# A change to a kernel

A Trainium2 kernel in raw Bass. Each change is traced through the code before it is run; then its result is given, and at the end why.

## The inputs

From the reference program:

~~~python
kernel_name = 'mk_seq_postln_d2_jaxref_r8_f2ff0c'
~~~

The reference program's inputs, by name, type and shape:

~~~text
L0_attn_x: float32 [2, 1024, 128]
L0_attn_Wq: float32 [128, 128]
L0_attn_bq: float32 [128]
L0_attn_Wk: float32 [128, 128]
L0_attn_bk: float32 [128]
L0_attn_Wv: float32 [128, 128]
L0_attn_bv: float32 [128]
L0_attn_Wo: float32 [128, 128]
L0_attn_bo: float32 [128]
L0_ffn_Wr: float32 [128, 8]
L0_ffn_br: float32 [8]
L0_ffn_W1: float32 [8, 128, 256]
L0_ffn_b1: float32 [8, 256]
L0_ffn_W2: float32 [8, 256, 128]
L0_ffn_b2: float32 [8, 128]
L1_attn_q_a: float32 [16, 128, 64]
L1_attn_q_b: float32 [16, 64, 8]
L1_attn_k_a: float32 [16, 128, 64]
L1_attn_k_b: float32 [16, 64, 8]
L1_attn_v_w: float32 [128, 128]
L1_attn_v_b: float32 [128]
L1_attn_o_w: float32 [128, 128]
L1_attn_o_b: float32 [128]
L1_ffn_q_w: float32 [128, 128]
L1_ffn_q_b: float32 [128]
L1_ffn_k_w: float32 [128, 64]
L1_ffn_k_b: float32 [64]
L1_ffn_v_w: float32 [128, 64]
L1_ffn_v_b: float32 [64]
L1_ffn_o_w: float32 [128, 128]
L1_ffn_o_b: float32 [128]
L1_ffn_router_w: float32 [128, 8]
L1_ffn_router_b: float32 [8]
L1_ffn_w1: float32 [8, 128, 256]
L1_ffn_b1: float32 [8, 256]
L1_ffn_w2: float32 [8, 256, 128]
L1_ffn_b2: float32 [8, 128]
~~~

## The kernel

This version passes the check below. Parts that the changes do not touch are left out, as marked.

~~~python
from contextlib import ExitStack
from itertools import accumulate
import concourse.bass as bass
from concourse import mybir
ALU = mybir.AluOpType
ACT = mybir.ActivationFunctionType
AX = mybir.AxisListType
F32 = mybir.dt.float32
BF16 = mybir.dt.bfloat16
U32 = mybir.dt.uint32
I32 = mybir.dt.int32
P = 128
B, S, D = 2, 1024, 128
T = B * S
NT = T // P
TB = S // P
H = 16
NH = B * H
E = 8
F = 2 * D
FB = F // P
CH = 512
NCH = T // CH
TPC = CH // P
CB = NCH // B
UNITS = NCH * E
BY_SEQUENCE = ((0, 1), (2, 3))
PARTS = 3
RING = 4
QUERY_ROWS = 61
AHEAD = 2
FOURS = [range(h, h + 4) for h in range(0, H, 4)]
Q = 32
LOWEST = -3.0e38
LN_EPS = 1e-5
RANK = 64
MIX = 0.3
class Attention:
    def __init__(self, layer, head_dim, scale_dim, causal):
        self.layer = layer
        self.hd = head_dim
        self.width = H * head_dim
        self.rows = PARTS * PARTS * head_dim
        self.dv = head_dim + 1
        self.groups = (3, 3, 3, 3, 2, 2) if causal else (4, 4, 4, 4)
        self.scale = float(scale_dim) ** -0.5
        self.causal = causal
        if causal:
            diagonal = [[(i, i, 1) for i in range(4 * c, 4 * c + 4)] for c in range(2)]
            self.by_query = diagonal + [
                [(7, 0, 4)], [(7, 4, 3), (1, 0, 1)], [(6, 0, 4)], [(6, 4, 2), (2, 0, 2)],
                [(5, 0, 4)], [(5, 4, 1), (3, 0, 3)], [(4, 0, 4)]]
            self.maxima = 3
            self.by_key = [
                [(i, i, 1, 3) for i in range(4)], [(0, 4, 4, 0)], [(1, 4, 4, 1)], [(2, 4, 4, 2)],
                [(1, 2, 2, 3), (5, 6, 2, 0)],
                [(4, 4, 1, 1), (5, 5, 1, 2), (6, 6, 1, 2), (7, 7, 1, 2)], [(3, 4, 4, 0)],
                [(0, 1, 3, 3), (2, 3, 1, 3)], [(4, 5, 3, 1), (6, 7, 1, 2)]]
            self.masked = (0, 5)
            self.batches = [range(0, 5), range(5, 9)]
            self.pv_order = [
                [(1, 0), (2, 0), (3, 0), (4, 0), (0, 0), (4, 1), (0, 1), (0, 2), (0, 3)],
                [(6, 0), (8, 0), (7, 0), (8, 1), (5, 1), (5, 0), (7, 1), (5, 2), (5, 3)]]
            self.adds = 3
        else:
            self.by_query = [[(i, 4 * c, 4)] for i in range(TB) for c in range(2)]
            self.maxima = 2
            self.by_key = [[(j, 4 * half, 4, 2 * half + j % 2)] for two in range(0, TB, 2) for half in range(2)
                           for j in range(two, two + 2)]
            self.masked = ()
            self.batches = [range(c, c + 4) for c in range(0, 16, 4)]
            self.pv_order = [[(c, 0) for c in batch] for batch in self.batches]
            self.adds = 1
        self.chunks = len(self.by_key)
    def query_diagonal(self, c):
        return self.causal and c < 2
ATTENTIONS = [Attention(0, 8, 8, True), Attention(1, 8, 8, True), Attention(2, 4, 4, False)]
class Head:
    def __init__(self, g):
        self.g = g
        self.a = ATTENTIONS[g // NH]
        self.n = g % NH
        self.b, self.h = self.n // H, self.n % H
        self.slot = g % RING
        ends = list(accumulate(self.a.groups))
        group = sum(self.h >= end for end in ends)
        self.at_in_group = self.h - ends[group] + self.a.groups[group]
        self.first_of_group = self.at_in_group == 0
        self.ends_group = self.h == ends[group] - 1
        self.v_slot = self.at_in_group + 3 * (group % 2) if self.a.causal else self.slot
        if self.a.causal:
            self.place = g % RING
            self.data_rows = [slice(0, 36), slice(64, 100)]
            self.query_rows = slice(0, P // 2 + QUERY_ROWS)
            self.key_rows = slice(0, P)
            self.max_row = P // 2 + QUERY_ROWS
        else:
            half = self.n // 2 % 2
            self.place = self.n % 2 + 2 * (self.n // 4 % 2)
            self.data_rows = [slice(64 * half, 64 * half + 36)]
            self.query_rows = slice(64 * half, 64 * half + QUERY_ROWS)
            self.key_rows = slice(64 * half, 64 * half + 64)
            self.max_row = 64 * half + QUERY_ROWS
    def batch_of(self, c):
        return next(k for k, batch in enumerate(self.a.batches) if c in batch)
    def probs_place(self, c):
        return c if self.a.causal else c % 8
HEADS = [Head(g) for g in range(3 * NH)]
RUNS = (range(0, NH), range(NH, 3 * NH))
CHUNKS = [sum(hd.a.chunks for hd in HEADS[:g]) for g in range(3 * NH + 1)]
BATCHES = [sum(len(hd.a.batches) for hd in HEADS[:g]) for g in range(3 * NH + 1)]
GROUP = [sum(hd.ends_group for hd in HEADS[:g]) for g in range(3 * NH + 1)]
GROUPS = [[hd for hd in HEADS if GROUP[hd.g] == i] for i in range(GROUP[-1])]
V_BEFORE = {hd.g: max((o.g for o in HEADS[:hd.g] if o.a.causal == hd.a.causal and o.v_slot == hd.v_slot), default=None)
            for hd in HEADS}
ADDS = [sum(heads[0].a.adds for heads in GROUPS[:i]) for i in range(len(GROUPS) + 1)]
def pv_before(g, c):
    if not HEADS[g].a.causal and c >= 8:
        return BATCHES[g] + (c - 8) // 4 + 1
    if g == 0:
        return 0
    if HEADS[g - 1].a.causal:
        return BATCHES[g - 1] + HEADS[g - 1].batch_of(c) + 1
    return BATCHES[g - 1] + (c + 8) // 4 + 1
def queries_upto(run, g, c):
    if g + AHEAD >= run.stop:
        return CHUNKS[run.stop]
    there, here = HEADS[g + AHEAD].a.chunks, HEADS[g].a.chunks
    return CHUNKS[g + AHEAD] + -(-(c + 1) * there // here)
FIRST_LATE = UNITS - 5
def is_late(f, m):
    return f == 0 and m >= FIRST_LATE
def early_scores(m, half):
    at = 2 * (2 * (m - FIRST_LATE) + half)
    first, upto = CHUNKS[NH], CHUNKS[NH + AHEAD] + 1
    return range(min(first + at, upto), min(first + at + 2, upto))
def query_chunk(i):
    g = next(g for g in range(3 * NH) if i < CHUNKS[g + 1])
    return g, i - CHUNKS[g]
def at_head(g, k):
    return (0, g, k) if g < NH else (2, g, k)
def at_unit(f, m, half):
    return (1 + 2 * f, m, half)
PLACES = ([at_head(g, k) for g in RUNS[0] for k in range(2)]
# ... lines 145 to 147 left out
BETWEEN = {place: [] for place in PLACES}
def later(place, by):
    return PLACES[PLACES.index(place) + by]
def put(place, *steps):
    BETWEEN[place].extend(steps)
def put_attention_out(L, b, place, at=range(10)):
    c0, c1 = BY_SEQUENCE[b]
    k = 2 * L + 1
    at = [later(place, i) for i in at]
# ... lines 157 to 170 left out
def put_routing(f, b, place, at=range(9)):
    c0, c1 = BY_SEQUENCE[b]
    for i, step in zip(at, (("logits", f, b), ("route_top", f, b), ("route_exp", f, b), ("route_weights", f, b),
                            ("route_gate", f, b), ("gateT", f, c0), ("gateT", f, c1), ("gb", f, c0), ("gb", f, c1))):
        put(later(place, i), step)
def put_qkv(L, c, place, offsets=range(4)):
    i = item(L, c, 0)
    def at(n):
        return later(place, offsets[n])
    put(at(0), ("qk", i))
    put(at(1), ("qk", i + 1), ("second", i))
    put(at(2), ("v", L, c), ("second", i + 1))
    put(at(3), ("third", i), ("third", i + 1))
    return at(3)
def item(L, c, w):
    return 2 * NCH + 2 * NCH * (L - 1) + 2 * c + w
def item_of(i):
    return 1 + (i - 2 * NCH) // (2 * NCH), i // 2 % NCH, i % 2
def put_stores(L, b, g, at_once, first=0):
    left = [("store", L, b, four, p) for four in range(first, len(FOURS)) for p in range(PARTS)]
    while left:
        n = at_once.pop(0) if at_once else 1
        put(at_head(g, 0), *left[:n])
        left, g = left[n:], g + 1
    return g
def put_norm(k, chunks, place, every=1):
    for c in chunks:
        put(place, ("stats", k, c))
    put(later(place, every), ("root", k, tuple(chunks)))
    for c in chunks:
        put(later(place, 2 * every), ("norm", k, c))
    return later(place, 3 * every)
# ... lines 203 to 208 left out
def put_next_qkv(c, place):
    place = put_norm(2, (c,), place)
    put(place, ("xT", 2, c))
    return put_qkv(1, c, later(place, 1))
# ... lines 213 to 221 left out
place = put_attention_out(1, 0, at_head(49, 1))
put_qkv(2, 0, place)
place = put_qkv(2, 1, later(place, 3))
put_stores(2, 0, later(place, 1)[1] + 1, [2, 1])
place = put_attention_out(1, 1, at_head(65, 1), (0, 1, 4, 5, 7, 8, 10, 12, 13, 16))
put_qkv(2, 2, place, (0, 1, 4, 6))
place = put_qkv(2, 3, place, (5, 8, 9, 11))
# ... lines 229 to 234 left out
THROUGH_BANK = [step for place in PLACES for step in BETWEEN[place]
                if step[0] in ("aT", "proj", "mla", "xT", "logits", "gateT", "gb", "qk", "v")]
TAKEN = {step: i + 1 for i, step in enumerate(THROUGH_BANK)}
ROOTS = [step for place in PLACES for step in BETWEEN[place] if step[0] == "root"]
NORMS = [step for place in PLACES for step in BETWEEN[place] if step[0] == "norm"]
ROOT_OF = {(step[1], c): i + 1 for i, step in enumerate(ROOTS) for c in step[2]}
NORM_OF = {step[1:]: i + 1 for i, step in enumerate(NORMS)}
STATS = [step for place in PLACES for step in BETWEEN[place] if step[0] == "stats"]
STATS_OF = {step[1:]: i + 1 for i, step in enumerate(STATS)}
assert all(len([step for step in BETWEEN[place] if step in TAKEN]) <= 1 for place in PLACES)
THIRDS = [step for place in PLACES for step in BETWEEN[place] if step[0] == "third"]
BIASES = [step for place in PLACES for step in BETWEEN[place] if step[0] == "bias"]
BIAS_OF = {step[1:]: i + 1 for i, step in enumerate(BIASES)}
assert [step[1] for step in THIRDS] == list(range(2 * NCH, 6 * NCH))
def build(nc, inp, out):
    ctx = ExitStack()
    with ctx:
        def sb(name, shape, dt=F32):
            return ctx.enter_context(nc.sbuf_tensor(name, shape, dt))
        sems = {}
        def sem(name):
            if name not in sems:
                sems[name] = ctx.enter_context(nc.semaphore(name))
            return sems[name]
        qk_dram = [nc.dram_tensor(f"qk_parts_{a.layer}", (B, 2, a.width, PARTS * PARTS, S), BF16, kind="Internal").ap()
# ... lines 260 to 262 left out
        x_plus = sb("x_plus", [P, NT, D])
        acc = sb("acc", [P, NT, D])
        parts = [sb("q_parts", [P, PARTS, T], BF16), sb("k_parts", [P, PARTS, T], BF16)]
        rest = sb("rest", [P, 4, CH])
        qk = sb("qk", [P, RING, 2, S], BF16)
        v_all = [sb("v8", [P, NH, TB, 9]), sb("v4", [P, NH, TB, 5])]
        v_heads = [sb("v_head8", [P, 6, TB, Q]), sb("v_head4", [P, RING, TB, Q])]
        probs = sb("probs", [P, 9, CH])
        sums = sb("sums", [P, 2, CH])
        by_quarter = sb("by_quarter", [P, 2, 4, 4, 27])
        pairs = sb("pairs", [P, 4, 27])
        total = sb("total", [P, 2, TB, 27])
        tile_max = sb("tile_max", [P, RING, TB, 3])
        neg_max = sb("neg_max", [P, RING, TB])
        neg_rest = sb("neg_rest", [P, 2, TB])
        neg_parts = sb("neg_parts", [P, RING, PARTS, TB], BF16)
        neg_rows = sb("neg_rows", [PARTS * TB, RING, P], BF16)
        den_inv = sb("den_inv", [P, 2, TB, 4])
        a_tok = sb("a_tok", [P, NT, D])
        aT = sb("aT", [P, T])
        hidden = probs[:, 0:4, :].rearrange("p (m f) c -> p m f c", f=FB)
        stats = sb("stats", [P, NT, 6])
        mean_var = sb("mean_var", [P, NT, 2])
        rstd = sb("rstd", [P, NT])
        shift = sb("shift", [P, NT])
        minus_half = sb("minus_half", [P, NT])
        logits = sb("logits", [P, NT, E])
        top = sb("top", [P, NT, E])
        top_at = sb("top_at", [P, NT, E], U32)
        top_f = sb("top_f", [P, NT, 2])
        small = sb("small", [P, 6, NT])
        pick = sb("pick", [P, 2, NT, E])
        gate = sb("gate", [P, NT, E])
        gateT = aT[0:E, :]
        iota_i = sb("iota_i", [P, E], I32)
        iota = sb("iota", [P, E])
        ident = sb("ident", [P, P])
        ident16 = sb("ident16", [P, P], BF16)
        mask16 = sb("mask16", [P, 4, P], BF16)
        w_sb = {n: sb("sb_" + n, list(ap.shape)) for n, (ap, _) in inp.items()
                if n not in ("x", "q_aT", "k_aT", "k_b")}
        w_sb["q_aT"] = acc[0:RANK]
        w_sb["k_aT"] = acc[RANK:P]
        w_sb["k_b"] = sb("sb_k_b", [P, H, D // H])[RANK:P]
        w_eff = [sb("wq_eff", [P, D]), sb("wk_eff", [P, D])]
        bank = [ctx.enter_context(nc.psum_tensor(f"bank{i}", [P, CH], F32)) for i in range(8)]
        S1 = [bank[0], bank[1], bank[6]]
        S2 = [bank[2], bank[3], bank[5]]
        SUM = bank[4]
        def hid_bank(f, m, fb):
            return bank[2 + fb] if is_late(f, m) else bank[2 * (m % 2) + fb]
        def y_bank(f, m):
            return (bank[5], bank[4])[m % 2] if is_late(f, m) else (bank[5], bank[6])[m % 2]
        SHARED = bank[7]
        FIRST = [bank[2], bank[3], bank[6], bank[7]]
        neg_ps = SHARED[0:PARTS * TB, 0:P // 2].bitcast(BF16)
        def v_head_of(a):
            return v_heads[0 if a.hd == 8 else 1]
        def v_of(a):
            return v_all[0 if a.hd == 8 else 1]
        groups = {}
        for n, (ap, g) in inp.items():
            if n != "x":
                route = n[:3] in ("wr_", "br_", "b2_")
                of_layer = {"bq0": "bias0", "bk0": "bias0", "bv0": "bias0", "woT0": "out0", "bo0": "out0"}
                groups.setdefault("route" + n[3:] if route else of_layer.get(n, g), []).append(n)
        def pieces(n):
            into, of = w_sb[n][:], inp[n][0]
            if len(of.shape) < 3 or of.shape[1] * of.shape[2] <= P or n in groups["low_rank"]:
                return [(into, of)]
            step = of.shape[1] // 4
            return [(into[:, i:i + step], of[:, i:i + step]) for i in range(0, of.shape[1], step)]
        def loaded(eng, g):
            eng.wait_ge(sem(f"loaded_{g}"), 16 * sum(len(pieces(n)) for n in groups[g]))
        def ge(eng, name, value):
            if value > 0:
                eng.wait_ge(sem(name), value)
        def taken(eng, *step):
            eng.wait_ge(sem("taken"), TAKEN[step])
        def full(eng, step):
            eng.wait_ge(sem("shared_full"), TAKEN[step])
        def qkv_weights(a):
            if a.layer == 0:
                return w_sb["wqT0"][:], w_sb["wkT0"][:], w_sb["wvT0"][:], w_sb["bv0"], w_sb["bq0"], w_sb["bk0"]
            if a.layer == 1:
                return w_eff[0][:], w_eff[1][:], w_sb["wvT1"][:], w_sb["bv1"], None, None
            return w_sb["wq2"][:], w_sb["wk2"][:], w_sb["wv2"][:], w_sb["bv2"], w_sb["bq2"], w_sb["bk2"]
        def qk_loaded(hd):
            wide = min(hd.g // RING + 1, 2 * NH // RING)
            return 16 * (2 * wide + hd.g // RING + 1 - wide)
        def tokens(c):
            return slice(CH * c, CH * (c + 1))
        def tiles(c):
            return slice(TPC * c, TPC * (c + 1))
        def of_sequence(b):
            return slice(TB * b, TB * (b + 1))
        def at_place_before(run, g, k):
            here = at_head(g, k)
            return None if here == at_head(run.start, 0) else later(here, -1)
        def bcast(ap):
            return ap.unsqueeze(2).to_broadcast([P, TB, E])
        LAST_TILES = [slice(NT - TPC, NT - 2), slice(NT - 2, NT)]
        LAST_Y = [bank[6], SUM]
# ... lines 366 to 368 left out
        def _(sp):
            def load(g):
                return [(g, into, of) for n in groups[g] for into, of in pieces(n)]
            def load_weight(g, into, of):
                sp.dma_start(into, of).then_inc(sem(f"loaded_{g}"), 16)
# ... lines 374 to 389 left out
            def load_head(g):
# ... lines 391 to 396 left out
                elif hd.n < 2 * RING:
                    sp.wait_ge(sem("scores_k"), CHUNKS[2 * NH - RING + hd.place + 1])
                else:
                    sp.wait_ge(sem("scores_k"), CHUNKS[g - 2 * RING + 1])
                each = a.hd // len(hd.data_rows)
                for i, into in enumerate(hd.data_rows):
                    first = a.hd * h + each * i
                    rows = qk_dram[a.layer][b, :, first:first + each].rearrange("w d r t -> (d r) w t")
                    sp.dma_start(qk[into, hd.place], rows).then_inc(sem(f"qk_in{hd.slot}"), 16)
            def load_max(g):
                hd = HEADS[g]
                sp.wait_ge(sem("neg_rows"), g + 1)
                sp.dma_start(qk[hd.max_row:hd.max_row + PARTS, hd.place, 0, :].rearrange("p (t q) -> p t q", q=P),
                             neg_rows[:, hd.slot, :]).then_inc(sem(f"max_in{hd.slot}"), 16)
            def between(place):
                for kind, *which in BETWEEN[place]:
                    if kind == "store":
                        store_part(*which)
            def head(run, g):
                hd = HEADS[g]
                if g + AHEAD + 1 < run.stop:
                    load_head(g + AHEAD + 1)
                if g + 1 < run.stop:
                    load_max(g + 1)
                for k in range(len(hd.a.batches)):
                    between(at_head(g, k))
            def load_x(c):
                sp.dma_start(x[:, tiles(c), :], inp["x"][0].rearrange("(t p) d -> p t d", p=P)[:, tiles(c), :]
                             ).then_inc(sem(f"loaded_x{c}"), 16)
# ... lines 426 to 461 left out
            def store_out(these):
                sp.dma_start(out.rearrange("(t p) d -> p t d", p=P)[:, these, :], x[:, these, :]
                             ).then_inc(sem("stored"), 16)
# ... lines 465 to 472 left out
        def _(pool):
            made = [0]
            linked = [0]
            def link(ins):
                linked[0] += 1
                ins.then_inc(sem("gpsimd_chain"), 1)
                pool.wait_ge(sem("gpsimd_chain"), linked[0])
            def constant(ins):
                made[0] += 1
                ins.then_inc(sem("constants"), 1)
            nc.gpsimd.memset(ident[:], 0.0).then_inc(sem("identity"), 1)
            pool.wait_ge(sem("identity"), 1)
            nc.gpsimd.affine_select(out=ident[:], in_=ident[:], compare_op=ALU.not_equal, fill=1.0, base=0,
                                    pattern=[[-1, P]], channel_multiplier=1).then_inc(sem("identity"), 1)
            constant(nc.gpsimd.memset(ident16[:], 0.0))
            constant(nc.gpsimd.memset(mask16[:], 0.0))
            pool.wait_ge(sem("constants"), made[0])
            constant(nc.gpsimd.affine_select(out=ident16[:], in_=ident16[:], compare_op=ALU.not_equal, fill=1.0, base=0,
                                             pattern=[[-1, P]], channel_multiplier=1))
            constant(nc.gpsimd.affine_select(out=mask16[:], in_=mask16[:], compare_op=ALU.is_ge, fill=LOWEST, base=0,
                                             pattern=[[0, 4], [-1, P]], channel_multiplier=1))
            constant(nc.gpsimd.memset(tile_max[:], LOWEST))
            constant(nc.gpsimd.memset(minus_half[:], -0.5))
            constant(nc.gpsimd.memset(qk[:, :, 0, :], 0.0))
            for v in v_all:
                constant(nc.gpsimd.memset(v[:, :, :, 0:1], 1.0))
            for v in v_heads:
                constant(nc.gpsimd.memset(v[:], 0.0))
            constant(nc.gpsimd.iota(iota_i[:], pattern=[[1, E]], base=0, channel_multiplier=0))
            pool.wait_ge(sem("constants"), made[0])
            constant(nc.gpsimd.tensor_copy(iota[:], iota_i[:]))
            pool.wait_ge(sem("constants"), made[0])
            assert made[0] == CONSTANTS
            def third(i, L, w, t):
                wd = ATTENTIONS[L].width
                pool.wait_ge(sem("part2"), i + 1)
                return nc.gpsimd.tensor_tensor(parts[w][0:wd, 2, t], rest[0:wd, i % 4, :], parts[w][0:wd, 1, t],
                                               ALU.subtract)
            def between(place):
                for kind, *which in BETWEEN[place]:
                    if kind == "bias":
                        L, c = which
                        if L == 0:
                            loaded(pool, "out0")
                            pool.wait_ge(sem(f"loaded_x{c}"), 16)
                        else:
                            loaded(pool, "attn1")
                            pool.wait_ge(sem("normed"), NORM_OF[(2, c)])
                        nc.gpsimd.tensor_tensor(x_plus[:, tiles(c), :], x[:, tiles(c), :],
                                                w_sb[f"bo{L}"][:].unsqueeze(1).to_broadcast([P, TPC, D]), ALU.add
                                                ).then_inc(sem("biased"), 1)
                    if kind == "third":
                        L, c, w = item_of(which[0])
                        third(which[0], L, w, tokens(c)).then_inc(sem("part3"), 1)
                    if kind == "root":
                        k, chunks = which
                        group = slice(TPC * chunks[0], TPC * (chunks[-1] + 1))
                        pool.wait_ge(sem("var"), STATS_OF[(k, chunks[-1])])
                        link(nc.gpsimd.tensor_scalar(rstd[:, group], mean_var[:, group, 1], LN_EPS, None, ALU.add))
                        link(nc.gpsimd.tensor_tensor(rstd[:, group], rstd[:, group], minus_half[:, group], ALU.pow))
                        link(nc.gpsimd.tensor_tensor(shift[:, group], mean_var[:, group, 0], rstd[:, group], ALU.mult))
# ... lines 534 to 537 left out
            def route_gate(f, b):
                s = of_sequence(b)
                pool.wait_ge(sem("route_weights"), B * f + b + 1)
                for i in range(2):
                    link(nc.gpsimd.tensor_tensor(pick[:, i, s], pick[:, i, s], bcast(small[:, 1 + i, s]), ALU.mult))
                nc.gpsimd.tensor_tensor(gate[:, s], pick[:, 0, s], pick[:, 1, s], ALU.add).then_inc(sem("gate"), 1)
            def take_v(g):
                hd = HEADS[g]
                a = hd.a
                if V_BEFORE[g] is not None:
                    pool.wait_ge(sem("pv"), BATCHES[V_BEFORE[g] + 1])
                if a.layer == 0 and hd.n == 0:
                    pool.wait_ge(sem("v_first"), NCH)
                if a.layer > 0 and hd.h == 0:
                    taken(pool, "v", a.layer, BY_SEQUENCE[hd.b][-1])
                at = a.dv * hd.at_in_group
                nc.gpsimd.tensor_copy(v_head_of(a)[:, hd.v_slot, :, at:at + a.dv], v_of(a)[:, hd.n, :, :]
                                      ).then_inc(sem("v_head"), 1)
            def split_max(g):
                slot = g % RING
                whole_m, rest_m = neg_max[:, slot, :], neg_rest[:, slot % 2, :]
                ge(pool, "neg_ps", g - RING + 1)
                pool.wait_ge(sem("neg_max"), g + 1)
                nc.gpsimd.tensor_copy(neg_parts[:, slot, 0, :], whole_m).then_inc(sem("neg_parts"), 1)
                pool.wait_ge(sem("neg_parts"), 4 * g + 1)
                nc.gpsimd.tensor_tensor(rest_m, whole_m, neg_parts[:, slot, 0, :], ALU.subtract
                                        ).then_inc(sem("neg_parts"), 1)
                pool.wait_ge(sem("neg_parts"), 4 * g + 2)
                nc.gpsimd.tensor_copy(neg_parts[:, slot, 1, :], rest_m).then_inc(sem("neg_parts"), 1)
                pool.wait_ge(sem("neg_parts"), 4 * g + 3)
                nc.gpsimd.tensor_tensor(neg_parts[:, slot, 2, :], rest_m, neg_parts[:, slot, 1, :], ALU.subtract
                                        ).then_inc(sem("neg_parts"), 1)
            def add_quarters(i):
# ... lines 571 to 575 left out
                if not a.causal:
                    nc.gpsimd.tensor_tensor(
                        total[:, i % 2, :, 0:wide].rearrange("p (half t) d -> p t half d", half=2),
                        q[:, :, 0:4:2, :], q[:, :, 1:4:2, :], ALU.add).then_inc(sem("total"), 1)
                    return
                ge(pool, "total", ADDS[i])
                nc.gpsimd.tensor_tensor(pairs[:, :, 0:wide], q[:, :, 0, :], q[:, :, 1, :], ALU.add).then_inc(sem("total"), 1)
                pool.wait_ge(sem("total"), ADDS[i] + 1)
                nc.gpsimd.tensor_tensor(total[:, i % 2, 4:8, 0:wide], pairs[:, :, 0:wide], q[:, :, 2, :], ALU.add
                                        ).then_inc(sem("total"), 1)
                nc.gpsimd.tensor_copy(total[:, i % 2, 0:4, 0:wide], q[:, :, 3, :]).then_inc(sem("total"), 1)
            def mask(g, which):
                c = HEADS[g].a.masked[which]
                p = probs[:, HEADS[g].probs_place(c), :].rearrange("p (t q) -> p t q", q=P)
                pool.wait_ge(sem("probs"), CHUNKS[g] + c + 1)
                nc.gpsimd.affine_select(out=p, in_=p, compare_op=ALU.is_ge, fill=0.0, base=0,
                                        pattern=[[0, 4], [1, P]], channel_multiplier=-1).then_inc(sem("masked"), 1)
            def head(run, g):
                hd = HEADS[g]
# ... lines 595 to 628 left out
        def _(act):
            def transposed_first(chunks):
                for c in chunks:
                    act.wait_ge(sem("xT_ps"), c + 1)
                    nc.scalar.activation(xT[:, tokens(c)], bank[c % 2][:], ACT.Copy).then_inc(sem("xT_first"), 1)
            def second(i, L, w, t):
                wd = ATTENTIONS[L].width
                if L == 0:
                    act.wait_ge(sem("rest"), i + 1)
                else:
                    taken(act, "qk", i)
                nc.scalar.activation(parts[w][0:wd, 1, t], rest[0:wd, i % 4, :], ACT.Copy).then_inc(sem("part2"), 1)
            def bias_of(L, w):
                bias = qkv_weights(ATTENTIONS[L])[4 + w]
                return {} if bias is None else {"bias": bias[0:ATTENTIONS[L].width, :]}
            def part1_first(m):
                b, w, c = items_first[m]
                act.wait_ge(sem("qk_ps"), m + 1)
                nc.scalar.activation(parts[w][:, 0, tokens(CB * b + c)], FIRST[m % 4][:], ACT.Identity, **bias_of(0, w)
                                     ).then_inc(sem("part1"), 1)
            def second_first(m):
                b, w, c = items_first[m]
                second(m, 0, w, tokens(CB * b + c))
# ... lines 652 to 717 left out
            def rows(g):
                act.wait_ge(sem("neg_ps"), g + 1)
                ge(act, f"max_in{g % RING}", 16 * (g // RING))
                nc.scalar.activation(neg_rows[:, g % RING, :], neg_ps, ACT.Copy).then_inc(sem("neg_rows"), 1)
            def take_sums(i):
                act.wait_ge(sem("pv"), BATCHES[GROUPS[i][-1].g + 1])
                ge(act, "out", i - 1)
                nc.scalar.activation(sums[:, i % 2, :], SUM[:], ACT.Copy).then_inc(sem("sums"), 1)
            def take_out(i):
                wide = GROUPS[i][0].a.dv * len(GROUPS[i])
                act.wait_ge(sem("out"), i + 1)
                ge(act, "total", ADDS[max(i - 1, 0)])
                nc.scalar.activation(by_quarter[:, i % 2, :, :, 0:wide],
                                     SHARED[:].rearrange("p (t g c) -> p t g c", t=4, g=4)[:, :, :, 0:wide],
                                     ACT.Copy).then_inc(sem("by_quarter"), 1)
            def head(run, g):
                hd = HEADS[g]
                group_done = g > run.start and HEADS[g - 1].ends_group
                for k, batch in enumerate(hd.a.batches):
                    for c in batch:
# ... lines 738 to 740 left out
                        nc.scalar.activation(probs[:, hd.probs_place(c), :], S2[i % len(S2)][:], ACT.Exp,
                                             scale=hd.a.scale).then_inc(sem("probs"), 1)
                        before = at_place_before(run, g, k)
                        if c == batch[2] and before is not None:
# ... lines 745 to 752 left out
                def hid(m):
                    at = UNITS * f + m
                    act.wait_ge(sem("hid_ps"), at + 1)
                    if m >= 2:
                        act.wait_ge(sem("y_ps"), at - 1)
                    for fb in range(FB):
                        e = m % E
                        nc.scalar.activation(hidden[:, m % 2, fb, :], hid_bank(f, m, fb)[:],
                                             ACT.Relu if f == 0 else ACT.Gelu,
                                             bias=w_sb[f"b1_{f}"][:, FB * e + fb:FB * e + fb + 1]
                                             ).then_inc(sem("hid"), 1)
# ... lines 764 to 781 left out
        def _(dve):
            linked = [0]
            def link(ins):
                linked[0] += 1
                ins.then_inc(sem("vector_chain"), 1)
                dve.wait_ge(sem("vector_chain"), linked[0])
            def v_out(a, c, ps):
                bv = qkv_weights(a)[3]
                for t in range(TPC):
                    tile = TPC * c + t
                    ins = nc.vector.tensor_tensor(
                        v_of(a)[:, H * (tile // TB):H * (tile // TB + 1), tile % TB, 1:a.dv],
                        ps[:, P * t:P * t + a.width].rearrange("p (h d) -> p h d", h=H),
                        bv[:].rearrange("p (h d) -> p h d", h=H), ALU.add)
                return ins
            def second_rest(i, L, w, t, ps):
                wd = ATTENTIONS[L].width
                bias = qkv_weights(ATTENTIONS[L])[4 + w]
                dve.wait_ge(sem("part1"), i + 1)
                if L > 0:
                    ge(dve, "part3", i - 3 - 2 * NCH)
                elif i >= 4:
                    dve.wait_ge(sem(("third_q", "third_k")[w]), i % 2 + 1)
                if bias is None:
                    return nc.vector.tensor_tensor(rest[0:wd, i % 4, :], ps[0:wd, :], parts[w][0:wd, 0, t], ALU.subtract)
                return nc.vector.scalar_tensor_tensor(rest[0:wd, i % 4, :], ps[0:wd, :], bias[0:wd, 0:1],
                                                      parts[w][0:wd, 0, t], ALU.add, ALU.subtract)
            def qkv_first():
                def rest_first(m):
                    b, w, c = items_first[m]
                    second_rest(m, 0, w, tokens(CB * b + c), FIRST[m % 4]).then_inc(sem("rest"), 1)
                def third_first(m):
                    b, w, c = items_first[m]
                    t = tokens(CB * b + c)
                    dve.wait_ge(sem("part2"), m + 1)
                    nc.vector.tensor_tensor(parts[w][:, 2, t], rest[:, m % 4, :], parts[w][:, 1, t], ALU.subtract
                                            ).then_inc(sem("third_q"), 1)
# ... lines 819 to 825 left out
                    rest_first(m + 3)
                    for cv in BY_SEQUENCE[b]:
                        dve.wait_ge(sem("v_ps"), cv + 1)
                        v_out(ATTENTIONS[0], cv, bank[4 + cv % 2]).then_inc(sem("v_first"), 1)
            def find_max(i):
                g, c = query_chunk(i)
                hd = HEADS[g]
                a = hd.a
                s1 = S1[i % len(S1)]
                dve.wait_ge(sem("scores_q"), i + 1)
                if c == 0:
                    ge(dve, "neg_max", g - RING + 1)
                if a.query_diagonal(c):
                    ins = nc.vector.tensor_reduce(tile_max[:, hd.slot, 4 * c:4 * c + 4, 0],
                                                  s1[:].rearrange("p (t k) -> p t k", k=P), AX.X, ALU.max)
                else:
                    at = 0
                    for t, first, count in a.by_query[c]:
                        which = (1 if a.causal else 0) + first // 4
                        ins = nc.vector.tensor_reduce(tile_max[:, hd.slot, t, which:which + 1],
                                                      s1[:, at:at + P * count], AX.X, ALU.max)
                        at += P * count
                ins.then_inc(sem("max_taken"), 1)
                if c == a.chunks - 1:
                    dve.wait_ge(sem("max_taken"), CHUNKS[g + 1])
                    ge(dve, "neg_parts", 4 * (g - RING + 1))
                    nc.vector.tensor_reduce(neg_max[:, hd.slot, :], tile_max[:, hd.slot, :, 0:a.maxima], AX.X, ALU.max,
                                            negate=True).then_inc(sem("neg_max"), 1)
            def normalise(i):
                first = GROUPS[i][0]
                a, G, h = first.a, len(GROUPS[i]), first.h
                o = total[:, i % 2, :, 0:G * a.dv].rearrange("p t (g d) -> p t g d", g=G)
                dve.wait_ge(sem("total"), ADDS[i + 1])
                nc.vector.reciprocal(den_inv[:, i % 2, :, 0:G], o[:, :, :, 0]).then_inc(sem("normalised"), 1)
                dve.wait_ge(sem("normalised"), 2 * i + 1)
                nc.vector.tensor_tensor(
                    a_tok[:, of_sequence(first.b), a.hd * h:a.hd * (h + G)].rearrange("p t (g d) -> p t g d", g=G),
                    o[:, :, :, 1:a.dv], den_inv[:, i % 2, :, 0:G].unsqueeze(3).to_broadcast([P, TB, G, a.hd]),
                    ALU.mult).then_inc(sem("normalised"), 1)
            def head(run, g, found):
                hd = HEADS[g]
                for k, batch in enumerate(hd.a.batches):
                    for c in batch:
# ... lines 869 to 872 left out
                        before = at_place_before(run, g, k)
                        if c == batch[2] and before is not None:
                            between(before)
                        if c == batch[3] and before is not None:
                            rests(before)
                    if k == 0 and g - 2 >= run.start and HEADS[g - 2].ends_group:
                        normalise(GROUP[g - 2])
                return found
            def layer_sum(k, c):
                t = tiles(c)
                f = k // 2 - 1
                dve.wait_ge(sem("y_taken"), UNITS * f + E * (c + 1))
                xt = x[:, t, :].rearrange("p t d -> p (t d)")
                xp = x_plus[:, t, :].rearrange("p t d -> p (t d)")
                if f == 0:
                    link(nc.vector.tensor_tensor(x_plus[:, t, :], x[:, t, :], acc[:, t, :], ALU.add))
                else:
                    link(nc.vector.scalar_tensor_tensor(xp, acc[:, t, :].rearrange("p t d -> p (t d)"), MIX, xt,
                                                        ALU.mult, ALU.add))
                    link(nc.vector.tensor_tensor(xp, xp, xt, ALU.add))
            def statistics(k, c):
                for t in range(TPC * c, TPC * (c + 1)):
                    ins = nc.vector.bn_stats(stats[:, t, :], x_plus[:, t, :])
                link(ins)
                for t in range(TPC * c, TPC * (c + 1)):
                    ins = nc.vector.bn_aggr(mean_var[:, t, :], stats[:, t, :])
                ins.then_inc(sem("var"), 1)
            def top_two(b):
                for t in range(TB * b, TB * (b + 1)):
                    ins = nc.vector.max(top[:, t, :], logits[:, t, :])
                link(ins)
                for t in range(TB * b, TB * (b + 1)):
                    ins = nc.vector.max_index(top_at[:, t, :], top[:, t, :], logits[:, t, :])
                link(ins)
            def route_first(f, b):
                s = of_sequence(b)
                nc.vector.tensor_tensor(logits[:, s, :], SHARED[:, 0:TB * E].rearrange("p (t e) -> p t e", e=E),
                                        w_sb[f"br_{f}"][:].unsqueeze(1).to_broadcast([P, TB, E]), ALU.add
                                        ).then_inc(sem("taken"), 1)
                taken(dve, "logits", f, b)
                if f == 1:
                    tmp = small[:, 3, s]
                    link(nc.vector.tensor_reduce(tmp, logits[:, s, :], AX.X, ALU.max))
                    nc.vector.tensor_tensor(logits[:, s, :], logits[:, s, :], bcast(tmp), ALU.subtract
                                            ).then_inc(sem("route_in"), 1)
            def route_top(f, b):
                s = of_sequence(b)
                if f == 0:
                    top_two(b)
                    nc.vector.tensor_tensor(small[:, 0, s], top[:, s, 1], top[:, s, 0], ALU.subtract
                                            ).then_inc(sem("route_in"), 1)
            def picked(s):
                link(nc.vector.tensor_copy(top_f[:, s, :], top_at[:, s, 0:2]))
                for i in range(2):
                    ins = nc.vector.tensor_tensor(pick[:, i, s], iota[:].unsqueeze(1).to_broadcast([P, TB, E]),
                                                  bcast(top_f[:, s, i]), ALU.is_equal)
                link(ins)
# ... lines 930 to 949 left out
            def between(place):
                for step in BETWEEN[place]:
                    kind, *which = step
                    if kind == "proj":
# ... lines 954 to 957 left out
                        nc.vector.tensor_tensor(x_plus[:, t, :], SHARED[:].rearrange("p (t d) -> p t d", d=D),
                                                x_plus[:, t, :], ALU.add).then_inc(sem("taken"), 1)
                    if kind == "stats":
                        k, c = which
# ... lines 962 to 980 left out
            def rests(place):
                for kind, *which in BETWEEN[place]:
                    if kind == "qk":
                        L, c, w = item_of(which[0])
                        second_rest(which[0], L, w, tokens(c), SHARED).then_inc(sem("taken"), 1)
# ... lines 986 to 1011 left out
            def last_units():
# ... lines 1013 to 1045 left out
                for i, two in enumerate(LAST_TILES):
# ... lines 1047 to 1050 left out
                    ins.then_inc(sem("last_normed"), 1)
            nc.vector.memset(qk[:, :, 1, :], 1.0).then_inc(sem("ones"), 1)
            loaded(dve, "bias0")
            qkv_first()
# ... lines 1055 to 1067 left out
        def _(pe):
            mm = nc.tensor.matmul
            tenant = ["", 0]
            def move_in(name, value):
                ge(pe, *tenant)
                tenant[:] = [name, value]
            def transpose_first(chunks):
                for c in chunks:
                    pe.wait_ge(sem(f"loaded_x{c}"), 16)
                    if c >= 2:
                        pe.wait_ge(sem("xT_first"), c - 1)
                    for t in range(TPC):
                        ins = nc.tensor.transpose(bank[c % 2][:, P * t:P * (t + 1)], x[:, TPC * c + t, :], ident[:])
                    ins.then_inc(sem("xT_ps"), 1)
            def values(a, c, ps):
                wv = qkv_weights(a)[2]
                for t in range(TPC):
                    tile = TPC * c + t
                    ins = mm(ps[:, P * t:P * t + a.width], xT[:, P * tile:P * (tile + 1)], wv, start=True, stop=True)
                return ins
            def qkv_first():
                def transposed_upto(b):
                    pe.wait_ge(sem("xT_first"), (b + 1) * CB)
                def queries_and_keys(b):
                    for m in range(4 * b, 4 * b + 4):
                        _, w, c = items_first[m]
                        ge(pe, "rest", m - 3)
                        mm(FIRST[m % 4][:], qkv_weights(ATTENTIONS[0])[w], xT[:, tokens(CB * b + c)],
                           start=True, stop=True).then_inc(sem("qk_ps"), 1)
                def values_first(b):
                    for cv in BY_SEQUENCE[b]:
                        ge(pe, "v_first", cv - 1)
                        values(ATTENTIONS[0], cv, bank[4 + cv % 2]).then_inc(sem("v_ps"), 1)
# ... lines 1101 to 1110 left out
            def effective_weights():
                loaded(pe, "low_rank")
                for h in range(H):
                    for w, (a_n, b_n) in enumerate((("q_aT", "q_b"), ("k_aT", "k_b"))):
                        ins = mm(bank[w][:, 8 * h:8 * h + 8], w_sb[a_n][:, h, :], w_sb[b_n][:, h, :],
                                 start=True, stop=True)
                        if h == H - 1:
                            ins.then_inc(sem(("eff_q", "eff_k")[w]), 1)
            def scores_by_query(i):
                g, c = query_chunk(i)
                hd = HEADS[g]
                a = hd.a
                s1 = S1[i % len(S1)]
                if c == 0:
                    pe.wait_ge(sem(f"qk_in{hd.slot}"), qk_loaded(hd))
                ge(pe, "max_taken", i + 1 - len(S1))
                first = True
                if a.query_diagonal(c):
                    mm(s1[:], ident16[:], mask16[:].rearrange("p t k -> p (t k)"), start=True, stop=False,
                       skip_group_check=True)
                    first = False
                at = 0
                for t, k0, count in a.by_query[c]:
                    ins = mm(s1[:, at:at + P * count], qk[hd.query_rows, hd.place, 0, P * t:P * (t + 1)],
                             qk[hd.query_rows, hd.place, 1, P * k0:P * (k0 + count)], start=first, stop=True,
                             skip_group_check=not first)
                    at += P * count
                ins.then_inc(sem("scores_q"), 1)
            def scores_by_key(g, c):
                hd = HEADS[g]
                i = CHUNKS[g] + c
                s2 = S2[i % len(S2)]
                if c == 0:
                    pe.wait_ge(sem(f"max_in{hd.slot}"), 16 * (g // RING + 1))
                ge(pe, "probs", i + 1 - len(S2))
                at = 0
                for j, q0, count, _ in hd.a.by_key[c]:
                    ins = mm(s2[:, at:at + P * count], qk[hd.key_rows, hd.place, 1, P * j:P * (j + 1)],
                             qk[hd.key_rows, hd.place, 0, P * q0:P * (q0 + count)], start=True, stop=True)
                    at += P * count
                ins.then_inc(sem("scores_k"), 1)
            def max_rows(g):
                pe.wait_ge(sem("neg_parts"), 4 * (g + 1))
                move_in("neg_rows", g + 1)
                nc.tensor.transpose(neg_ps, neg_parts[:, g % RING].rearrange("p c t -> p (c t)"), ident16[:]
                                    ).then_inc(sem("neg_ps"), 1)
            def probs_by_v(g, k):
# ... lines 1158 to 1167 left out
                for c, b in a.pv_order[k]:
                    if c in a.masked and (c, b) == next(y for y in a.pv_order[k] if y[0] == c):
                        pe.wait_ge(sem("masked"), 2 * g + a.masked.index(c) + 1)
                    j, q0, count, quarter = a.by_key[c][b]
                    at = P * sum(blk[2] for blk in a.by_key[c][:b])
                    half, q = q0 // 4, P * (q0 % 4)
                    this = (c, b, half, quarter)
                    ins = mm(SUM[Q * quarter:Q * (quarter + 1), q:q + P * count], v_head_of(a)[:, hd.v_slot, j, :],
                             probs[:, hd.probs_place(c), at:at + P * count],
                             start=this in opens and hd.first_of_group, stop=this in closes and hd.ends_group,
                             skip_group_check=True)
                ins.then_inc(sem("pv"), 1)
            def turn_sums(i):
                pe.wait_ge(sem("sums"), i + 1)
                move_in("by_quarter", i + 1)
                for t in range(4):
                    ins = nc.tensor.transpose(SHARED[:, P * t:P * (t + 1)], sums[:, i % 2, P * t:P * (t + 1)], ident[:])
                ins.then_inc(sem("out"), 1)
# ... lines 1186 to 1278 left out
                def up(m):
                    c, e = m // E, m % E
                    ge(pe, "hid", FB * (UNITS * f + m - (0 if is_late(f, m - 1) else 1)))
                    for fb in range(FB):
                        ins = mm(hid_bank(f, m, fb)[:], w_sb[f"w1_{f}"][:, e, P * fb:P * (fb + 1)],
                                 xT[:, tokens(c)], start=True, stop=True)
                    ins.then_inc(sem("hid_ps"), 1)
# ... lines 1286 to 1341 left out
CONSTANTS = 13
def kernel(**inputs):
# ... lines 1344 to 1351 left out
    def give(name, a, group):
        a = np.ascontiguousarray(a)
        arrays["in_" + name] = a
        inp[name] = (nc.dram_tensor("in_" + name, a.shape, _mybir.dt.from_np(a.dtype), kind="ExternalInput").ap(), group)
    def over_tokens(row):
        return np.broadcast_to(row.reshape(1, -1), (P, row.size))
# ... lines 1358 to 1370 left out
    def experts(f, wr, br, w1, b1, w2, b2):
        give(f"wr_{f}", g[wr], f"ffn{f}")
        give(f"br_{f}", over_tokens(g[br]), f"ffn{f}")
        give(f"w1_{f}", g[w1].transpose(1, 0, 2), f"ffn{f}")
        give(f"b1_{f}", g[b1].reshape(E * FB, P).T, f"ffn{f}")
        give(f"w2_{f}", g[w2].reshape(E, FB, P, D).transpose(2, 0, 1, 3), f"ffn{f}")
        give(f"b2_{f}", g[b2], f"ffn{f}")
# ... lines 1378 to 1393 left out
    out = nc.dram_tensor("out_x", (T, D), F32, kind="ExternalOutput").ap()
# ... lines 1395 to 1398 left out
~~~

## The check

Each version is built for the chip and then run in the instruction-level simulator with its race detector on. The run must end, and the outputs must be finite and agree with the reference within bounds. A version can fail by a data race, a semaphore race, a deadlock, NaN or inf, wrong values, a read of memory that it has not written, or a refusal by the build. The simulator fills memory that was never written with NaN and refuses most reads of bytes that still belong to an earlier tile.

## Change 1, to the kernel above

~~~diff
--- before.py
+++ after.py
@@ -46,11 +46,9 @@
         self.scale = float(scale_dim) ** -0.5
         self.causal = causal
         if causal:
-            diagonal = [[(i, i, 1) for i in range(4 * c, 4 * c + 4)] for c in range(2)]
-            self.by_query = diagonal + [
-                [(7, 0, 4)], [(7, 4, 3), (1, 0, 1)], [(6, 0, 4)], [(6, 4, 2), (2, 0, 2)],
-                [(5, 0, 4)], [(5, 4, 1), (3, 0, 3)], [(4, 0, 4)]]
-            self.maxima = 3
+            self.by_query = [
+                [(3, 0, 4)], [(7, 0, 4)], [(7, 4, 4)], [(6, 0, 4)], [(6, 4, 3), (0, 0, 1)],
+                [(5, 0, 4)], [(5, 4, 2), (1, 0, 2)], [(4, 0, 4)], [(4, 4, 1), (2, 0, 3)]]
             self.by_key = [
                 [(i, i, 1, 3) for i in range(4)], [(0, 4, 4, 0)], [(1, 4, 4, 1)], [(2, 4, 4, 2)],
                 [(1, 2, 2, 3), (5, 6, 2, 0)],
@@ -64,7 +62,6 @@
             self.adds = 3
         else:
             self.by_query = [[(i, 4 * c, 4)] for i in range(TB) for c in range(2)]
-            self.maxima = 2
             self.by_key = [[(j, 4 * half, 4, 2 * half + j % 2)] for two in range(0, TB, 2) for half in range(2)
                            for j in range(two, two + 2)]
             self.masked = ()
@@ -72,8 +69,8 @@
             self.pv_order = [[(c, 0) for c in batch] for batch in self.batches]
             self.adds = 1
         self.chunks = len(self.by_key)
-    def query_diagonal(self, c):
-        return self.causal and c < 2
+    def ends_at_diagonal(self, t, first, count):
+        return self.causal and first + count - 1 == t
 ATTENTIONS = [Attention(0, 8, 8, True), Attention(1, 8, 8, True), Attention(2, 4, 4, False)]
 class Head:
     def __init__(self, g):
@@ -272,7 +269,7 @@
         by_quarter = sb("by_quarter", [P, 2, 4, 4, 27])
         pairs = sb("pairs", [P, 4, 27])
         total = sb("total", [P, 2, TB, 27])
-        tile_max = sb("tile_max", [P, RING, TB, 3])
+        tile_max = sb("tile_max", [P, RING, TB, 2])
         neg_max = sb("neg_max", [P, RING, TB])
         neg_rest = sb("neg_rest", [P, 2, TB])
         neg_parts = sb("neg_parts", [P, RING, PARTS, TB], BF16)
@@ -298,7 +295,7 @@
         iota = sb("iota", [P, E])
         ident = sb("ident", [P, P])
         ident16 = sb("ident16", [P, P], BF16)
-        mask16 = sb("mask16", [P, 4, P], BF16)
+        future = sb("future", [P, 4 * P])
         w_sb = {n: sb("sb_" + n, list(ap.shape)) for n, (ap, _) in inp.items()
                 if n not in ("x", "q_aT", "k_aT", "k_b")}
         w_sb["q_aT"] = acc[0:RANK]
@@ -485,12 +482,12 @@
             nc.gpsimd.affine_select(out=ident[:], in_=ident[:], compare_op=ALU.not_equal, fill=1.0, base=0,
                                     pattern=[[-1, P]], channel_multiplier=1).then_inc(sem("identity"), 1)
             constant(nc.gpsimd.memset(ident16[:], 0.0))
-            constant(nc.gpsimd.memset(mask16[:], 0.0))
+            constant(nc.gpsimd.memset(future[:], 0.0))
             pool.wait_ge(sem("constants"), made[0])
             constant(nc.gpsimd.affine_select(out=ident16[:], in_=ident16[:], compare_op=ALU.not_equal, fill=1.0, base=0,
                                              pattern=[[-1, P]], channel_multiplier=1))
-            constant(nc.gpsimd.affine_select(out=mask16[:], in_=mask16[:], compare_op=ALU.is_ge, fill=LOWEST, base=0,
-                                             pattern=[[0, 4], [-1, P]], channel_multiplier=1))
+            constant(nc.gpsimd.affine_select(out=future[:, 3 * P:4 * P], in_=future[:, 3 * P:4 * P], compare_op=ALU.is_ge,
+                                             fill=LOWEST, base=0, pattern=[[-1, P]], channel_multiplier=1))
             constant(nc.gpsimd.memset(tile_max[:], LOWEST))
             constant(nc.gpsimd.memset(minus_half[:], -0.5))
             constant(nc.gpsimd.memset(qk[:, :, 0, :], 0.0))
@@ -835,21 +832,21 @@
                 dve.wait_ge(sem("scores_q"), i + 1)
                 if c == 0:
                     ge(dve, "neg_max", g - RING + 1)
-                if a.query_diagonal(c):
-                    ins = nc.vector.tensor_reduce(tile_max[:, hd.slot, 4 * c:4 * c + 4, 0],
-                                                  s1[:].rearrange("p (t k) -> p t k", k=P), AX.X, ALU.max)
-                else:
-                    at = 0
-                    for t, first, count in a.by_query[c]:
-                        which = (1 if a.causal else 0) + first // 4
-                        ins = nc.vector.tensor_reduce(tile_max[:, hd.slot, t, which:which + 1],
-                                                      s1[:, at:at + P * count], AX.X, ALU.max)
-                        at += P * count
+                at = 0
+                for t, first, count in a.by_query[c]:
+                    largest = tile_max[:, hd.slot, t, first // 4:first // 4 + 1]
+                    if a.ends_at_diagonal(t, first, count):
+                        ins = nc.vector.tensor_tensor_reduce(
+                            out=s1[:, at:at + P * count], in0=s1[:, at:at + P * count], in1=future[:, P * (4 - count):4 * P],
+                            scale=1.0, scalar=LOWEST, op0=ALU.add, op1=ALU.max, accum_out=largest)
+                    else:
+                        ins = nc.vector.tensor_reduce(largest, s1[:, at:at + P * count], AX.X, ALU.max)
+                    at += P * count
                 ins.then_inc(sem("max_taken"), 1)
                 if c == a.chunks - 1:
                     dve.wait_ge(sem("max_taken"), CHUNKS[g + 1])
                     ge(dve, "neg_parts", 4 * (g - RING + 1))
-                    nc.vector.tensor_reduce(neg_max[:, hd.slot, :], tile_max[:, hd.slot, :, 0:a.maxima], AX.X, ALU.max,
+                    nc.vector.tensor_reduce(neg_max[:, hd.slot, :], tile_max[:, hd.slot], AX.X, ALU.max,
                                             negate=True).then_inc(sem("neg_max"), 1)
             def normalise(i):
                 first = GROUPS[i][0]
@@ -1124,16 +1121,10 @@
                 if c == 0:
                     pe.wait_ge(sem(f"qk_in{hd.slot}"), qk_loaded(hd))
                 ge(pe, "max_taken", i + 1 - len(S1))
-                first = True
-                if a.query_diagonal(c):
-                    mm(s1[:], ident16[:], mask16[:].rearrange("p t k -> p (t k)"), start=True, stop=False,
-                       skip_group_check=True)
-                    first = False
                 at = 0
                 for t, k0, count in a.by_query[c]:
                     ins = mm(s1[:, at:at + P * count], qk[hd.query_rows, hd.place, 0, P * t:P * (t + 1)],
-                             qk[hd.query_rows, hd.place, 1, P * k0:P * (k0 + count)], start=first, stop=True,
-                             skip_group_check=not first)
+                             qk[hd.query_rows, hd.place, 1, P * k0:P * (k0 + count)], start=True, stop=True)
                     at += P * count
                 ins.then_inc(sem("scores_q"), 1)
             def scores_by_key(g, c):
~~~

### Trace

1. Hunks in order.
 - `by_query` for causal layers becomes nine new chunks with no diagonal chunks, and `maxima` is removed there.
 - `maxima` is removed for layer 2, and `query_diagonal` becomes `ends_at_diagonal(t, first, count)`.
 - `tile_max` goes from 3 to 2 in its last dimension.
 - `mask16` [P,4,P] BF16 becomes `future` [P,512] F32.
 - The Pool constants now set up `future` by a memset and an `affine_select` on columns 384:512.
 - `find_max` uses `tensor_tensor_reduce` on blocks that end at the diagonal, writing back into S1 (banks 0, 1, 6), with `accum_out` in `tile_max`. The final reduce reads all of `tile_max[:, hd.slot]`.
 - `scores_by_query` loses the mask matmul. Every matmul has `start=True, stop=True`.

2. Does the new `by_query` cover each causal (t, key) once?
 - t=0: (0,0,1). t=1: (1,0,2). t=2: (2,0,3). t=3: (3,0,4).
 - t=4: (4,0,4) and (4,4,1). t=5: (5,0,4) and (5,4,2). t=6: (6,0,4) and (6,4,3). t=7: (7,0,4) and (7,4,4).
 - Each t has keys 0..t exactly. Widths per chunk are 4,4,4,4,3+1,4,2+2,4,1+3 blocks, so each is 512 columns and one bank.
 - There are nine chunks. `self.chunks = len(self.by_key)` also counts nine entries in the causal `by_key`. `CHUNKS`, `queries_upto` and `early_scores` therefore keep their numbers.

3. Does `first + count - 1 == t` choose the right blocks?
 - (3,0,4): 3==3, yes. (7,0,4): 3, no. (7,4,4): 7, yes. (6,4,3): 6, yes. (0,0,1): 0, yes. (5,4,2): 5, yes. (1,0,2): 1, yes. (4,4,1): 4, yes. (2,0,3): 2, yes. (4,0,4), (5,0,4) and (6,0,4): no.
 - All eight diagonal tiles are masked, and no full block is. Layer 2 returns False because `self.causal` is False.

4. Does the mask line up?
 - `future` is 0 in columns 0:384. In 384:512 the pattern `[[-1, P]]` with multiplier 1 keeps 0 where p - k >= 0 and fills LOWEST elsewhere.
 - The slice `future[:, P * (4 - count):4 * P]` is 0:512 for count 4, 128:512 for 3, 256:512 for 2 and 384:512 for 1. Its length equals P*count, and its last 128 columns are the triangle.
 - In S1 the stationary operand is the query, so the partition is query p and the column is key k. The last block of a diagonal piece is key tile t, so the triangle falls where it should.
 - A score plus -3.0e38 stays in fp32 range for ordinary scores. Every query row has its own key unmasked, so the maximum is real.

5. Do the `tile_max` indices fit?
 - `first // 4` is 0 or 1 in all entries: (7,4,4) gives 1 and (0,0,1) gives 0. For layer 2, `(i, 4*c, 4)` also gives 0 and 1.
 - For causal t=0..3 index 1 is never written by Vector. It holds LOWEST from `memset(tile_max[:], LOWEST)`, so the final reduce over both is right.
 - Could layer 2 leave values there for a causal head? Heads 0..63 are causal and 64..95 are layer 2, which come last, so no.
 - The final reduce reads [P,8,2] over X into [P,8], and every element was initialised.

6. Is `future` written before Vector reads it?
 - Pool counts: `ident16` 1, `future` memset 2, a wait at 2, the `affine_select`s 3 and 4, `tile_max` 5, `minus_half` 6, `qk` 7, `v_all` 8 and 9, `v_heads` 10 and 11, iota 12, the copy 13. `CONSTANTS = 13` is kept, and the wait at 2 orders the memset before the in-place select.
 - The Vector wait on "constants" would be in lines left out (1055 to 1067, or upstream in `load_head`). The printed dependency is this: `find_max(0)` writes `tile_max`, whose Pool memset is count 5, and its `scores_q` comes from a matmul over `qk` rows zeroed at count 7. Whatever orders those two before the first head needs a count above 4, so it covers both `future` writes.
 - The removed PE block carried no wait of its own, so no order is lost with it. The PE read of `ident16` in `max_rows` remains.

7. Is the in-place write to S1 ordered with PE?
 - Chunk i=0 uses bank 0, i=1 bank 1, i=2 bank 6, and i=3 bank 0 again. PE at i=3 runs `ge(pe, "max_taken", 1)`. Vector raises it from the last instruction of chunk 0.
 - With two instructions in a chunk, as in [(6,4,3),(0,0,1)], only the second increments. The Trainium skill describes the VectorE queue as strict FIFO, with the next op not starting until the pipe empties. The first instruction's write is thus behind the increment too.
 - Middle trip: head 1, c=4 is i=13, so 13 % 3 = 1, bank 1. PE needs `max_taken` 11, meaning chunk 10, which also used bank 1. That closes the reuse.
 - Last causal trip: head 63, c=8 is i=575, where PE waits for 573 (chunk 572, the same bank).
 - Other tenants of banks 0, 1 and 6 in the feed-forward phase needed the chunk's reads finished before. The new write is complete at the same increment.

8. Is the accumulator read by the final reduce in time?
 - The accumulator output is a second engine instruction belonging to the op, and a following read on the same engine can be stale without a semaphore.
 - `dve.wait_ge(sem("max_taken"), CHUNKS[g + 1])` stands before the final reduce. For g=0 it waits for 9, including the last chunk's (2,0,3). The stale read is excluded.
 - Reuse of a slot by head g+4 has `ge(dve, "neg_max", g - RING + 1)`, for g=4 the value 1.

9. Are the operands legal?
 - in0 is in PSUM and in1 in SBUF, so only one tensor input comes from PSUM. `out` is fp32 in PSUM, a 4-byte dtype. `accum_out` is [P,1] fp32 in SBUF.
 - All start at partition 0. There is one SBUF tensor input, so the quadrant hazard does not arise.
 - The Trainium skill does not say which ops `tensor_tensor_reduce` accepts or how `scale` and `scalar` act. Read plainly, the op adds, scales by 1 and takes the maximum from LOWEST, which gives the value of step 4. This is the remaining uncertainty.

10. Do the matmuls without the mask group behave?
 - In [(6,4,3),(0,0,1)] the second `start=True` clears the bank's written bits but no data. Neither group accumulates afterwards, so columns 0:384 survive.
 - The earlier [(7,4,3),(1,0,1)] issued the same two-group form with `skip_group_check=False`, and the skill's clear-bits-not-data rule makes it sound.
 - `ins` is always the chunk's last matmul, and it carries the increment.

11. Space: `future` adds 2048 - 1024 bytes and `tile_max` drops from 384 to 256, a net growth of 896 bytes per partition. The full total cannot be formed because allocations and weights are left out.

12. Weighing: coverage, mask alignment, slot contents, bank reuse and constants all close. The riskiest new access is the in-place PSUM write by Vector, closed by `ge(pe, "max_taken", i + 1 - len(S1))`. What is left is the builder's acceptance of the new instruction and the unseen space margin. The forecast is that the version will pass.

Verdict before the run: it passes the check (chance of passing: 84 in 100).

### Result

The version passed the check. It also gave the right result on a Trainium2 chip.

## Why change 1 passed

A near version failed with a data race:

~~~text
RaceCondition: Single-core race (core 0)
WRITE(seen) without proper synchronization with prior op WRITE(seen) which is DVE instruction #30, but this WRITE is only synchronized with DVE instructions through #21.
Prior Instruction I-6781 : DVE TENSOR_TENSOR_REDUCE_ADD_MAX wait:S[scores_q]>=1 out=[dt.float32@seen_set:[[512, 128], [1, 512]], dt.float32@tile_max_set+6:[[64, 128], [1, 1]]] in=[dt.float32@bank0_set:[[512, 128], [1, 512]], dt.float32@future_set:[[512, 128], [1, 512]], -300000000000000000000000000000000000000, 1] isa_opcode=174 verify=True op_name=TENSOR_TENSOR_REDUCE_ADD_MAX rd1_en=True subdim=0 shape=CustomDveShape.TTSS imm2=0.0 row=1 perf_max=0 stateful=False 
[cut]
~~~

From that version to this one:

~~~diff
--- before.py
+++ after.py
@@ -297,5 +297,4 @@
         ident16 = sb("ident16", [P, P], BF16)
         future = sb("future", [P, 4 * P])
-        seen = sb("seen", [P, 4 * P])
         w_sb = {n: sb("sb_" + n, list(ap.shape)) for n, (ap, _) in inp.items()
                 if n not in ("x", "q_aT", "k_aT", "k_b")}
@@ -839,5 +838,5 @@
                     if a.ends_at_diagonal(t, first, count):
                         ins = nc.vector.tensor_tensor_reduce(
-                            out=seen[:, 0:P * count], in0=s1[:, at:at + P * count], in1=future[:, P * (4 - count):4 * P],
+                            out=s1[:, at:at + P * count], in0=s1[:, at:at + P * count], in1=future[:, P * (4 - count):4 * P],
                             scale=1.0, scalar=LOWEST, op0=ALU.add, op1=ALU.max, accum_out=largest)
                     else:
~~~

The riskiest point is the full-width result that `tensor_tensor_reduce` must write somewhere. Here `out=s1[:, at:at + P * count]` sends it back over the scores it read, with disjoint columns within a chunk. Chunk i and chunk i+3 share a bank. Vector's increment of `max_taken` releases PE through `ge(pe, "max_taken", i + 1 - len(S1))`, and PE's matmul then raises `scores_q`, on which Vector waits with `dve.wait_ge(sem("scores_q"), i + 1)`. Each overwrite is thereby ordered after the previous one.

The near version sent every result to one `seen` buffer. Its message names a write to `seen` by DVE instruction #30, the one waiting for `scores_q>=1` with `bank0` as input, so chunk 0. A later write to `seen` is ordered only through DVE #21. The later instruction is cut off. It is likely chunk 2, `(7, 4, 4)`, since chunk 1, `(7, 0, 4)`, ends off the diagonal. At i=2 PE's threshold is 0, so this chain does not reach back to chunk 0.

The deciding rule, from the message, is that queue order alone does not order two Vector writes of the same bytes. The Trainium skill page on VectorE agrees in spirit: the DRAIN is not a data-visibility fence.

The trace in hindsight. The forecast was right. Step 7 decided it, by the `max_taken` wait on bank reuse; it left out the return leg through `scores_q`. Step 7 gives only half of the rule in "with the next op not starting until the pipe empties": the VectorE page does say that, but adds that a next op that is not held starts earlier, and that the DRAIN is no data-visibility fence, so the first write's place behind the increment does not follow from it. The other recounted numbers hold: 9, 11, 573 and 896.

Step 6 rested on unseen waits for `constants`, and the clause in step 7 on other tenants of the banks rested on left-out lines. The result settles the open doubts of steps 9 and 11: the builder accepts the instruction, the space suffices, and the chip run gave the right values.

To carry over. When a fused reduce also needs a full-width output, trace the semaphore chain between successive writes of that output: a shared scratch buffer whose successive writes no chain orders needs its own wait or an explicit drain, while writing back to an input bank can inherit the bank's reuse handshake.
